# A change to a kernel

A Trainium2 kernel in Tile for eight cores. Each change is traced through the code before it is run; then its result is given, and at the end why.

## The inputs

From the reference program:

~~~python
kernel_name = 'mk_sandwich_d1_jaxref_r8_123417'
~~~

The reference program's inputs, by name, type and shape, before any split over the cores:

~~~text
L0_attn_X: bfloat16 [2, 1024, 128]
L0_attn_Wq: bfloat16 [128, 128]
L0_attn_Wv: bfloat16 [128, 128]
L0_attn_q_norm_w: bfloat16 [16, 8]
L0_attn_v_norm_w: bfloat16 [16, 8]
L0_ffn_Wqkv: bfloat16 [6, 128, 3072]
L0_ffn_q_scale: bfloat16 [6, 64]
L0_ffn_k_scale: bfloat16 [6, 64]
L0_ffn_Wo: bfloat16 [6, 1024, 128]
L0_ffn_ln_g: bfloat16 [6, 128]
L0_ffn_ln_b: bfloat16 [6, 128]
L0_ffn_W1: bfloat16 [6, 128, 682]
L0_ffn_b1: bfloat16 [6, 682]
L0_ffn_W2: bfloat16 [6, 341, 128]
L0_ffn_b2: bfloat16 [6, 128]
~~~

## The kernel

This version passes the check below. Parts that the changes do not touch are left out, as marked.

~~~python
import math
import ml_dtypes
import numpy as np
import concourse.bass as bass
from concourse import mybir
BF = mybir.dt.bfloat16
F32 = mybir.dt.float32
ALU = mybir.AluOpType
ACTF = mybir.ActivationFunctionType
AX = mybir.AxisListType
NCORES = 8
DEPTH = 6
T = 256
HALO = 32
NP = 8
INNER = 341
SET_EXP = "natural_log_exp_and_others"
SET_GELU = "gelu_and_others"
C24 = float(2.0**24)
def input_shard_spec():
    return {"L0_attn_X": ("core_a", ("core_b", "hbm"), None)}
def _consts():
    p = np.arange(128)
# ... lines 24 to 27 left out
    base = (half + 0.4 * 64) / (1.4 * 64)
    sgn = np.where(d < 32, 1.0, -1.0)
    c = {}
    c["ident"] = np.eye(128)
    c["cmat"] = np.eye(128) - 1.0 / 128
    c["odiv"] = np.full((128, 128), 1.0 / 128)
    c["perm"] = np.eye(128)[p ^ 32]
    c["oblk"] = (p[:, None] // 64 == np.arange(2)[None]).astype(float)
    ow = np.zeros((128, 4, 64))
    for w in range(4):
# ... lines 38 to 43 stand in the diff
        tr = (t - 112.0)[None]
        sc = base[:, None] ** (sign_pow * tr / 16.0)
        ang = theta[:, None] * tr
        return np.stack([np.cos(ang) * sc * mul, np.sin(ang) * sc * sgn[:, None] * mul], 1).reshape(128, -1)
    c["bq"] = tab(np.arange(0.0, T), 1.0, 8.0 * 4096)
    c["bk"] = tab(np.arange(-HALO * 1.0, T), -1.0, 4096.0)
    NEG = -1.0e30
    i = (p % 32)[:, None]
    kk = np.arange(64)[None]
    c["msA"] = np.where((kk >= i) & (kk <= i + 32), 0.0, NEG)
    kt = (p % 64)[:, None]
    it = np.arange(32)[None]
    mt = np.where((kt >= it) & (kt <= it + 32), 0.0, NEG)
    c["mtA"] = np.repeat(mt[:, None], 4, 1).reshape(128, 128)
    off, cols, arrs = {}, 0, []
    for k, v in c.items():
        off[k] = (cols, v.shape[1])
        cols += v.shape[1]
        arrs.append(v)
    main = np.concatenate(arrs, 1).astype(ml_dtypes.bfloat16)
    ms_first = np.where((p[:, None] < 32) & (kk < 32), NEG, c["msA"])
    mt_first = np.repeat(mt[:, None], 4, 1)
    mt_first[:, 0] = np.where(kt < 32, NEG, mt_first[:, 0])
    rank = []
    for r in range(NCORES):
        first = r % 4 == 0
        ms = ms_first if first else c["msA"]
        mtb = mt_first.reshape(128, 128) if first else c["mtA"]
        flag = np.full((128, 1), 0.0 if first else 1.0)
        pm = np.zeros((128, 8))
        for q in range(NCORES):
            if q // 4 == r // 4 and q < r:
                pm[:, q] = 1.0
# ... lines 77 to 82 stand in the diff
    V, S, G, PE = nc.vector, nc.scalar, nc.gpsimd, nc.tensor
    main_np, off, rank_np, identf_np = _consts()
    main_d = nc.inline_tensor(main_np, name="cmain")
    rank_d = nc.inline_tensor(rank_np, name="crank")
    identf_d = nc.inline_tensor(identf_np, name="cidentf")
    NM = main_np.shape[1]
    NR = rank_np.shape[2]
    groups = [list(range(NCORES))]
# ... lines 91 to 100 stand in the diff
        x0 = cp.tile([128, 2, 128], BF, name="x0")
        nc.sync.dma_start(out=x0[:], in_=ins["L0_attn_X"].rearrange("o (t p) d -> p (o t) d", p=128))
        cm = cp.tile([128, NM], BF, name="cm")
        nc.scalar.dma_start(out=cm[:], in_=main_d[:, :])
        wqv = cp.tile([128, 2, 128], BF, name="wqv")
        nc.sync.dma_start(out=wqv[:, 0, :], in_=ins["L0_attn_Wq"][:, :])
        nc.sync.dma_start(out=wqv[:, 1, :], in_=ins["L0_attn_Wv"][:, :])
        qvw = cp.tile([128, 2, 128], BF, name="qvw")
        nc.sync.dma_start(out=qvw[:, 0, :], in_=ins["L0_attn_q_norm_w"].rearrange("h d -> (h d)").partition_broadcast(128))
        nc.sync.dma_start(out=qvw[:, 1, :], in_=ins["L0_attn_v_norm_w"].rearrange("h d -> (h d)").partition_broadcast(128))
        rk = cp.tile([128, NR], BF, name="rk")
        nc.sync.dma_start(out=rk[:], in_=rank_d[bass.ds(pid_s, 1), :, :].rearrange("o p f -> p (o f)"))
        identf = cp.tile([128, 128], F32, name="identf")
        nc.sync.dma_start(out=identf[:], in_=identf_d[:, :])
        NV = 11 * 128
        rows = cp.tile([DEPTH, NV], BF, name="rows")
        G.memset(rows[:], 0.0)
# ... lines 118 to 125 left out
        wqkv, wo, w1, w2 = [], [], [], []
        for i in range(DEPTH):
            a = wp.tile([128, 3072], BF, name=f"wqkv{i}")
# ... lines 129 to 140 left out
        def C(k, lo=0, hi=None):
            o, n = off[k]
            return cm[:, o + lo : o + (n if hi is None else hi)]
        ident = C("ident")
        msB = rk[:, 0:64]
        mtB = rk[:, 64:192]
        eps = cp.tile([128, 2], F32, name="eps")
# ... lines 148 to 151 left out
        flag = rkf[:, 0:1]
        pm = rkf[:, 1:9]
        pre = [S.preload_act_table_set(SET_EXP)]
        def nosync(a, b, why="table order"):
            tc.add_manual_dep(a.ins, b.ins.name, mybir.DependencyInfo(mybir.DependencyClass.NoSync, mybir.DependencyReason.DATA), reason=why)
        def expact(*a, **k):
            r = S.activation(*a, **k)
            nosync(r, pre[0])
            return r
        def rsqrt(out, in_, scale=1.0, bias=None, tmp_shape=None, tag="rs"):
            t = sp.tile(tmp_shape, F32, name="rst" + tag)
            expact(t[:], in_, ACTF.Ln, scale=scale, **({} if bias is None else {"bias": bias}))
            expact(out, t[:], ACTF.Exp, scale=-0.5)
        vt = cp.tile([128, 11, DEPTH], F32, name="vt")
        vps = pp.tile([128, 11, 8], BF, name="vps", tag="ps")
# ... lines 167 to 169 left out
        def layernorm_nat(src, dst, mv_name):
            mv = sp.tile([128, 2, 2], F32, name="mv" + mv_name)
            for t in range(2):
                st = sp.tile([128, 6], F32, name="st" + mv_name)
                V.bn_stats(st[:], src[t])
                V.bn_aggr(mv[:, t, :], st[:])
            rs = sp.tile([128, 2, 1], F32, name="rs" + mv_name)
            rsqrt(rs[:], mv[:, :, 1:2], bias=eps[:, 0:1], tmp_shape=[128, 2, 1], tag="ln")
            for t in range(2):
                V.tensor_scalar(dst[t], src[t], mv[:, t, 0:1], rs[:, t, :], op0=ALU.subtract, op1=ALU.mult)
        kn = cp.tile([128, 2, 128], BF, name="kn")
        layernorm_nat([x0[:, t, :] for t in range(2)], [kn[:, t, :] for t in range(2)], "a")
        tps = pp.tile([128, 4, 128], BF, name="tps", tag="ps")
        for t in range(2):
            PE.transpose(tps[:, t, :], kn[:, t, :], ident)
            PE.transpose(tps[:, 2 + t, :], wqv[:, t, :], ident)
        tsb = cp.tile([128, 4, 128], BF, name="tsb")
        S.copy(tsb[:], tps[:])
        qvn = cp.tile([128, 2, 256], BF, name="qvn")
        qv = ps("qv")
        for t in range(2):
            PE.matmul(qv[:, 256 * t : 256 * t + 256], tsb[:, t, :], tsb[:, 2:4, :], start=True, stop=True)
        sq = sp.tile([128, 512], F32, name="sq0")
        S.square(sq[:], qv[:])
        ss0 = sp.tile([128, 64], F32, name="ss0")
        V.tensor_reduce(ss0[:], sq[:].rearrange("p (g e) -> p g e", e=8), axis=AX.X, op=ALU.add)
        rr0 = sp.tile([128, 64], F32, name="rr0")
        rsqrt(rr0[:], ss0[:], scale=0.125, bias=eps[:, 1:2], tmp_shape=[128, 64], tag="rms")
        qvf = sp.tile([128, 512], F32, name="qvf")
        V.tensor_tensor(qvf[:].rearrange("p (g e) -> p g e", e=8), qv[:].rearrange("p (g e) -> p g e", e=8), rr0[:].unsqueeze(2).to_broadcast([128, 64, 8]), op=ALU.mult)
        V.tensor_tensor(qvn[:], qvf[:].rearrange("p (t c) -> p t c", t=2), qvw[:].rearrange("p a b -> p (a b)").unsqueeze(1).to_broadcast([128, 2, 256]), op=ALU.mult)
        sps = ps("sps")
        for t in range(2):
            PE.matmul(sps[:, 128 * t : 128 * t + 128], kn[:, t, :], qvn[:, t, 128:256], start=True, stop=True)
        bmA = C("bm")
        sm = sp.tile([128, 2, 16, 8], F32, name="sm")
        V.tensor_tensor(sm[:], sps[:, 0:256].rearrange("p (t h e) -> p t h e", t=2, e=8), bmA.unsqueeze(1).unsqueeze(3).to_broadcast([128, 2, 16, 8]), op=ALU.mult)
# ... lines 207 to 218 stand in the diff
        qT = cp.tile([128, 2, 128], BF, name="qT")
        S.copy(qT[:], qtp[:])
        oloc = cp.tile([128, 2, 128], F32, name="oloc")
        for t in range(2):
            kv = sp.tile([128, 16, 8, 8], BF, name="kv")
            V.tensor_tensor(
                kv[:],
                kn[:, t, :].rearrange("p (h d) -> p h d", d=8).unsqueeze(3).to_broadcast([128, 16, 8, 8]),
                qvn[:, t, 128:256].rearrange("p (h e) -> p h e", e=8).unsqueeze(2).to_broadcast([128, 16, 8, 8]),
                op=ALU.mult,
            )
            for hh in range(2):
                cs = ps("cs")
                PE.matmul(cs[:], C("tri"), kv[:, 8 * hh : 8 * hh + 8].rearrange("p h d e -> p (h d e)"), start=True, stop=True)
                pr = sp.tile([128, 64, 8], F32, name="pr")
                V.tensor_tensor(pr[:], cs[:].rearrange("p (g e) -> p g e", e=8), qvn[:, t, 64 * hh : 64 * hh + 64].unsqueeze(2).to_broadcast([128, 64, 8]), op=ALU.mult)
                V.tensor_reduce(
                    oloc[:, t, 64 * hh : 64 * hh + 64].rearrange("p (h e) -> p h e", e=8),
                    pr[:].rearrange("p (h d) e -> p h e d", d=8),
                    axis=AX.X,
                    op=ALU.add,
                )
        gm = sp.tile([128, 8, 8], F32, name="gm")
        V.tensor_tensor(gm[:], gath[:], pm.unsqueeze(2).to_broadcast([128, 8, 8]), op=ALU.mult)
        car = sp.tile([128, 2, 8], F32, name="car")
        V.tensor_reduce(car[:, 0, :], gm[:].rearrange("p r e -> p e r"), axis=AX.X, op=ALU.add)
        V.tensor_tensor(car[:, 1, :], car[:, 0, :], sc[:, 0, :], op=ALU.add)
        cb = sp.tile([128, 2, 16, 8], BF, name="cb")
        V.tensor_tensor(cb[:], bmA.unsqueeze(1).unsqueeze(3).to_broadcast([128, 2, 16, 8]), car[:].unsqueeze(2).to_broadcast([128, 2, 16, 8]), op=ALU.mult)
        ocp = ps("ocp")
        for t in range(2):
            PE.matmul(ocp[:, 128 * t : 128 * t + 128], qT[:, t, :], cb[:, t].rearrange("p h e -> p (h e)"), start=True, stop=True)
        osum = sp.tile([128, 2, 128], F32, name="osum")
        V.tensor_tensor(osum[:], ocp[:, 0:256].rearrange("p (t c) -> p t c", t=2), oloc[:], op=ALU.add)
        oln = sp.tile([128, 2, 128], F32, name="oln")
        layernorm_nat([osum[:, t, :] for t in range(2)], [oln[:, t, :] for t in range(2)], "b")
        x1 = cp.tile([128, 2, 128], F32, name="x1")
        V.tensor_tensor(x1[:], oln[:], x0[:], op=ALU.add)
        xin = sp.tile([128, 2, 128], F32, name="xin")
        layernorm_nat([x1[:, t, :] for t in range(2)], [xin[:, t, :] for t in range(2)], "c")
        xtp = ps("xtp")
        for t in range(2):
# ... lines 261 to 508 stand in the diff
~~~

## The check

Each version is built for the chip and then run in the instruction-level simulator with its race detector on. The run must end, and the outputs must be finite and agree with the reference within bounds. A version can fail by a data race, a semaphore race, a deadlock, NaN or inf, wrong values, a read of memory that it has not written, or a refusal by the build. The simulator fills memory that was never written with NaN and refuses most reads of bytes that still belong to an earlier tile. Tile gives a tile its slot at its first write; tiles of one tag take their slots in the order in which the code first writes them, while other ready work may be reordered; a deadlock over slots is found when the kernel is built.

## Change 1, to the kernel above

~~~diff
--- before.py
+++ after.py
@@ -38,6 +38,14 @@
         ow[32 * w : 32 * w + 32, w, :] = 1.0
     c["ow"] = ow.reshape(128, 256)
     c["ndelta"] = -(p[:, None] % 32 == np.arange(32)[None]).astype(float)
+    s16 = np.zeros((128, 8, 16))
+    sbt = np.zeros((128, 8, 128))
+    for j in range(8):
+        for par in range(2):
+            s16[64 * par : 64 * par + 64, j, 2 * j + par] = 1.0
+            sbt[2 * j + par, j, 64 * par : 64 * par + 64] = 1.0
+    c["s16"] = s16.reshape(128, 128)
+    c["sbt"] = sbt.reshape(128, 1024)
     c["tri"] = (p[:, None] <= p[None]).astype(float)
     c["bm"] = (p[:, None] // 8 == np.arange(16)[None]).astype(float)
     def tab(t, sign_pow, mul):
@@ -77,6 +85,91 @@
         rank.append(np.concatenate([ms, mtb, flag, pm, np.zeros((128, 1))], 1))
     rank = np.stack(rank).astype(ml_dtypes.bfloat16)
     return main, off, rank, np.eye(128, dtype=np.float32)
+HOP = 170
+class _Val:
+    def __init__(self, tag=None, ap=None):
+        self.tag, self.ap, self.writers, self.refs, self.slot = tag, ap, [], 0, None
+class _Op:
+    __slots__ = ("eng", "cost", "fn", "deps", "succ", "vals", "prio", "left", "ready", "fin", "mode", "idx")
+class _Sched:
+    def __init__(self, slots):
+        self.ops, self.slots = [], slots
+    def op(self, eng, cost, fn, r=(), w=(), after=(), mode=0):
+        o = _Op()
+        o.eng, o.cost, o.fn, o.mode, o.idx = eng, cost, fn, mode, len(self.ops)
+        o.deps, o.succ, o.vals = set(), [], list(dict.fromkeys([*r, *w]))
+        for v in r:
+            o.deps.update(v.writers)
+        for v in w:
+            if v.tag is not None:
+                o.deps.update(v.writers)
+            v.writers.append(o)
+        o.deps.update(after)
+        for v in o.vals:
+            v.refs += 1
+        self.ops.append(o)
+        return o
+    def run(self):
+        for o in self.ops:
+            for d in o.deps:
+                d.succ.append(o)
+        for o in reversed(self.ops):
+            o.prio = o.cost + max([s.prio + (HOP if s.eng != o.eng else 0) for s in o.succ], default=0)
+            o.left, o.ready = len(o.deps), 0.0
+        free = {k: [(0.0, t) for t in v] for k, v in self.slots.items()}
+        lastref = {}
+        efree, emode = {}, {}
+        ready = [o for o in self.ops if not o.left]
+        done = 0
+        while done < len(self.ops):
+            best = None
+            cand = []
+            for o in ready:
+                t = max(o.ready, efree.get(o.eng, 0.0))
+                if o.mode != emode.get(o.eng, 0):
+                    t += 60
+                ok = True
+                for v in o.vals:
+                    if v.tag is not None and v.slot is None:
+                        if not free[v.tag]:
+                            ok = False
+                            break
+                        t = max(t, min(free[v.tag], key=lambda x: x[0])[0])
+                if ok:
+                    cand.append((t, o))
+            assert cand, "no schedulable operation: " + str([(k, len(v)) for k, v in free.items() if not v])
+            tmin = {}
+            for t, o in cand:
+                tmin[o.eng] = min(tmin.get(o.eng, 1e18), t)
+            eng = min(tmin, key=tmin.get)
+            t, o = max(((t, o) for t, o in cand if o.eng == eng and t <= tmin[eng] + 60), key=lambda x: (x[1].prio, -x[1].idx))
+            ready.remove(o)
+            for v in o.vals:
+                if v.tag is not None and v.slot is None:
+                    k = min(range(len(free[v.tag])), key=lambda q: free[v.tag][q][0])
+                    v.slot = free[v.tag].pop(k)[1]
+                    v.ap = v.slot
+            o.fn()
+            o.fin = t + o.cost
+            efree[o.eng] = o.fin
+            emode[o.eng] = o.mode
+            for v in o.vals:
+                v.refs -= 1
+                if v.tag is not None:
+                    lastref[id(v)] = max(lastref.get(id(v), 0.0), o.fin)
+                    if v.refs == 0:
+                        free[v.tag].append((lastref[id(v)] + HOP, v.slot))
+            for s in o.succ:
+                s.left -= 1
+                s.ready = max(s.ready, o.fin + (HOP if s.eng != o.eng else 0))
+                if not s.left:
+                    ready.append(s)
+            done += 1
+        return max(efree.values())
+def _act(n):
+    return 93 + 0.77 * n
+def _dve(n, fast=False):
+    return 68 + (0.52 if fast else 1.04) * n
 def kernel(tc, ins, outs):
     from contextlib import ExitStack
     nc = tc.nc
@@ -91,10 +184,25 @@
     with ExitStack() as es:
         cp = es.enter_context(tc.sbuf_pool(name="cp", bufs=1))
         wp = es.enter_context(tc.sbuf_pool(name="wp", bufs=1))
-        sp = es.enter_context(tc.sbuf_pool(name="sp", bufs=2))
-        pp = es.enter_context(tc.psum_pool(name="pp", bufs=8))
+        sp = es.enter_context(tc.sbuf_pool(name="sp", bufs=1))
+        es1 = es.enter_context(ExitStack())
+        pp = es1.enter_context(tc.psum_pool(name="pp", bufs=8))
         def ps(name="ps", dt=F32, n=512):
             return pp.tile([128, n], dt, name=name, tag="ps")
+        gath = cp.tile([128, 8, 8], F32, name="gath")
+        evx = [cp.tile([128, 8, 33], BF, name=f"evx{i}") for i in range(DEPTH)]
+        evy = [cp.tile([128, 8, 2], BF, name=f"evy{i}") for i in range(DEPTH)]
+        eo = cp.tile([128, 8, 256], BF, name="eo")
+        cc = es.enter_context(
+            tc.collective(
+                replica_groups=groups,
+                shared_outs=[gath[:], eo[:]] + [e[:] for e in evx] + [e[:] for e in evy],
+                sems=2 + 2 * DEPTH,
+            )
+        )
+        def gather(dst, src, k):
+            inc = cc.remote_dma_broadcast_einops(dst, src, remote_sem=cc.sems[k], repeat="R p f -> S p R f")
+            cc.wait_inc(cc.sems[k], inc, acquire=[dst])
         pid_s = nc.sync.partition_id()
         pid_v = nc.vector.partition_id()
         prev_v = nc.vector.snap((pid_v + 7) % 8)
@@ -207,12 +315,9 @@
         sc = cp.tile([128, 3, 8], F32, name="sc")
         V.tensor_reduce(sc[:, 0:2, :], sm[:].rearrange("p t h e -> p t e h"), axis=AX.X, op=ALU.add)
         V.tensor_tensor(sc[:, 2, :], sc[:, 0, :], sc[:, 1, :], op=ALU.add)
-        gath = cp.tile([128, 8, 8], F32, name="gath")
         send0 = cp.tile([128, 8], F32, name="send0")
         V.tensor_copy(send0[:], sc[:, 2, :])
-        with tc.collective(replica_groups=groups, shared_outs=[gath[:]], sems=1) as cc:
-            inc = cc.remote_dma_broadcast_einops(gath[:], send0[:], remote_sem=cc.sems[0], repeat="R p f -> S p R f")
-            cc.wait_inc(cc.sems[0], inc, acquire=[gath[:]])
+        gather(gath[:], send0[:], 0)
         qtp = pp.tile([128, 2, 128], BF, name="qtp", tag="ps")
         for t in range(2):
             PE.transpose(qtp[:, t, :], qvn[:, t, 0:128], ident)
@@ -261,248 +366,320 @@
             PE.transpose(xtp[:, 128 * t : 128 * t + 128], xin[:, t, :], identf[:])
         XT = sp.tile([128, T], F32, name="XT")
         V.tensor_copy(XT[:], xtp[:, 0:256])
-        last_gelu = [None]
-        def exchange_x(XT, i):
-            hx = sp.tile([128, 33], BF, name="hx")
-            V.tensor_copy(hx[:], XT[:, T - 33 : T])
-            ev = cp.tile([128, 8, 33], BF, name=f"evx{i}")
-            with tc.collective(replica_groups=groups, shared_outs=[ev[:]], sems=1) as cc:
-                inc = cc.remote_dma_broadcast_einops(ev[:], hx[:], remote_sem=cc.sems[0], repeat="R p f -> S p R f")
-                cc.wait_inc(cc.sems[0], inc, acquire=[ev[:]])
-            return ev
-        def exchange_y(YT, i):
-            hy = sp.tile([128, 2], BF, name="hy")
-            V.tensor_copy(hy[:], YT[:, T - 2 : T])
-            ev = cp.tile([128, 8, 2], BF, name=f"evy{i}")
-            with tc.collective(replica_groups=groups, shared_outs=[ev[:]], sems=1) as cc:
-                inc = cc.remote_dma_broadcast_einops(ev[:], hy[:], remote_sem=cc.sems[0], repeat="R p f -> S p R f")
-                cc.wait_inc(cc.sems[0], inc, acquire=[ev[:]])
-            return ev
-        def write_shift(XS, base, XT, lo, hi):
-            S.copy(XS[0:64, base + lo : base + hi], XT[0:64, lo:hi])
-            n = hi + 1 if hi < T else hi
-            V.tensor_copy(XS[64:128, base + lo + 1 : base + n], XT[64:128, lo : n - 1])
+        XT0 = cp.tile([128, T], F32, name="XT0")
+        V.tensor_copy(XT0[:], xtp[:, 0:256])
+        b1c = cp.tile([128, 6, DEPTH], F32, name="b1c")
+        lnb = cp.tile([128, DEPTH], BF, name="lnb")
+        V.tensor_copy(lnb[:], vt[:, 7, :])
+        CH = [128, 128, 85]
+        fb = pp.tile([128, 512], F32, name="fb", tag="ps")
+        V.memset(fb[:, 0 : 6 * DEPTH], 0.0)
         for i in range(DEPTH):
-            evx = exchange_x(XT, i)
-            XS = sp.tile([128, HALO + T], BF, name="XS")
-            write_shift(XS, HALO, XT, 128, T)
-            write_shift(XS, HALO, XT, 0, 128)
-            qtab = sp.tile([128, 2, T], BF, name="qtab")
-            ktab = sp.tile([128, 2, HALO + T], BF, name="ktab")
-            G.tensor_scalar(qtab[:], C("bq").rearrange("p (a t) -> p a t", a=2), vt[:, 9, i : i + 1], None, op0=ALU.mult)
-            G.tensor_scalar(ktab[:], C("bk").rearrange("p (a t) -> p a t", a=2), vt[:, 10, i : i + 1], None, op0=ALU.mult)
-            V.tensor_scalar(XS[0:64, 0:32], evx[0:64, bass.ds(prev_v, 1), 1:33].rearrange("p o f -> p (o f)"), flag[0:64], None, op0=ALU.mult)
-            V.tensor_scalar(XS[64:128, 0:33], evx[64:128, bass.ds(prev_v, 1), 0:33].rearrange("p o f -> p (o f)"), flag[64:128], None, op0=ALU.mult)
-            KH = sp.tile([128, NP, HALO + T], BF, name="KH")
-            QH = sp.tile([128, NP, T], BF, name="QH")
-            def qk(kind, lo, n):
+            for c in range(6):
+                n = CH[c % 3]
+                o = 341 * (c // 3) + 128 * (c % 3)
+                PE.matmul(fb[0:n, 6 * i + c : 6 * i + c + 1], w1[i][:, o : o + n], lnb[:, i : i + 1], start=True, stop=True, skip_group_check=True)
+            G.tensor_scalar(w1[i][:], w1[i][:], vt[:, 6, i : i + 1], None, op0=ALU.mult)
+        w1g = w1
+        V.tensor_tensor(b1c[:], fb[:, 0 : 6 * DEPTH].rearrange("p (i c) -> p c i", c=6), vt[:, 0:6, :], op=ALU.add)
+        es1.close()
+        pb = es.enter_context(tc.psum_pool(name="pb", bufs=1))
+        banks = [pb.tile([128, 512], F32, name=f"bank{k}") for k in range(8)]
+        def many(tag, n, shape, dt=BF):
+            return [cp.tile(shape, dt, name=f"{tag}_{k}") for k in range(n)]
+        sch = _Sched(
+            {
+                "ps": banks,
+                "qb": many("qb", 6, [128, 512]),
+                "sq": many("sq", 8, [128, 512]),
+                "t12": many("t12", 8, [128, 2, 512]),
+                "ssb": many("ssb", 4, [128, 128], F32),
+                "lt": many("lt", 4, [128, 128], F32),
+                "rn": many("rn", 4, [128, 128]),
+                "rbs": many("rbs", 5, [128, 512]),
+                "m": many("m", 3, [128, 8], F32),
+                "dm": many("dm", 4, [128, 8, 32]),
+                "pt": many("pt", 4, [128, 4, 4, 32]),
+                "rd": many("rd", 4, [128, 8]),
+                "oT": many("oT", 4, [128, 512]),
+                "csq": many("csq", 2, [128, T]),
+                "rst": many("rst", 2, [128, T], F32),
+                "rsf": many("rsf", 2, [128, T], F32),
+                "xn": many("xn", 2, [128, T]),
+                "gl": many("gl", 3, [128, T], F32),
+                "hT": many("hT", 2, [128, 3, T]),
+                "tab": many("tab", 2, [128, 2 * T + 2 * HALO + 2 * T]),
+            }
+        )
+        op = sch.op
+        Val = _Val
+        XSt = many("XS", 2, [128, HALO + T + 2])
+        YSt = many("YS", 2, [128, T + 2])
+        XTt = many("XT", 2, [128, T], F32)
+        YTt = many("YT", 2, [128, T], F32)
+        KHt = many("KH", 2, [128, NP, HALO + T])
+        QHt = many("QH", 2, [128, NP, T])
+        V2t = many("V2", 3, [128, 4, NP, 64])
+        for t_ in XSt:
+            G.memset(t_[0:64, HALO + T : HALO + T + 2], 0.0)
+        for t_ in YSt:
+            G.memset(t_[0:64, T : T + 2], 0.0)
+            V.memset(t_[64:128, T : T + 2], 0.0)
+        def layer(i, XT, vXT):
+            XS, YS, YT, KH, QH, XN = XSt[i % 2], YSt[i % 2], YTt[i % 2], KHt[i % 2], QHt[i % 2], XTt[i % 2]
+            vXSa, vXSb, vh = Val(), Val(), Val()
+            op("ACT", _act(T), lambda: S.copy(XS[0:64, HALO : HALO + T], XT[0:64, :]), r=[vXT], w=[vXSa])
+            op("DVE", 200, lambda: V.tensor_copy(XS[64:128, HALO + 1 : HALO + T + 1], XT[64:128, :]), r=[vXT], w=[vXSb])
+            vev = Val()
+            op("POOL", 100, lambda: None, r=[vXSa, vXSb], w=[vev])
+            vev2 = Val()
+            def sendx():
+                gather(evx[i][:], XS[:, HALO + T - HALO : HALO + T + 1], 2 + 2 * i)
+            op("POOL", 60, sendx, r=[vXSa, vXSb], w=[vev])
+            op("NET", 1500, lambda: None, r=[vev], w=[vev2])
+            def halo():
+                V.tensor_scalar(XS[0:64, 0:32], evx[i][0:64, bass.ds(prev_v, 1), 0:32].rearrange("p o f -> p (o f)"), flag[0:64], None, op0=ALU.mult)
+                V.tensor_scalar(XS[64:128, 0:33], evx[i][64:128, bass.ds(prev_v, 1), 0:33].rearrange("p o f -> p (o f)"), flag[64:128], None, op0=ALU.mult)
+            op("DVE", 250, halo, r=[vev2], w=[vh])
+            tab = Val("tab")
+            def mktab():
+                G.tensor_scalar(tab.ap[:, 0 : 2 * T], C("bq"), vt[:, 9, i : i + 1], None, op0=ALU.mult)
+                G.tensor_scalar(tab.ap[:, 2 * T :], C("bk"), vt[:, 10, i : i + 1], None, op0=ALU.mult)
+            op("POOL", 3200, mktab, w=[tab])
+            vH = {}
+            def qk(kind, lo, n, xdeps, g):
                 wofs = 0 if kind == "q" else 1024
-                tab_ = qtab if kind == "q" else ktab
                 tb = 0 if kind == "q" else HALO
                 dst = QH if kind == "q" else KH
                 hp = min(512 // n, NP)
+                N = hp * n
                 rhs = XS[:, HALO + lo : HALO + lo + n]
-                ss = pp.tile([128, 16], F32, name="ss", tag="ps")
-                t12s = []
+                ss = Val("ps")
+                us = []
                 for h0 in range(0, NP, hp):
-                    pj = ps("pj")
-                    pjv = pj[:, 0 : hp * n]
-                    for j in range(hp):
-                        c0 = wofs + 128 * (h0 + j)
-                        PE.matmul(pj[:, j * n : j * n + n], wqkv[i][:, c0 : c0 + 128], rhs, start=True, stop=True)
-                    qb = sp.tile([128, hp, n], BF, name=f"qb{n}", bufs=4)
-                    S.copy(qb[:], pjv.rearrange("p (j n) -> p j n", n=n))
-                    sqb = sp.tile([128, hp, n], BF, name=f"sqb{n}", bufs=4)
-                    G.tensor_tensor(sqb[:], qb[:], qb[:], op=ALU.mult)
-                    t12 = sp.tile([128, 2, hp, n], BF, name=f"t12{n}", bufs=4)
-                    V.tensor_tensor(
-                        t12[:],
-                        qb[:].unsqueeze(1).to_broadcast([128, 2, hp, n]),
-                        tab_[:, :, tb + lo : tb + lo + n].unsqueeze(2).to_broadcast([128, 2, hp, n]),
-                        op=ALU.mult,
-                    )
-                    t12s.append(t12)
-                    for j in range(hp):
-                        PE.matmul(ss[0:n, 2 * (h0 + j) : 2 * (h0 + j) + 2], sqb[:, j, :], C("oblk"), start=True, stop=True)
-                ssb = sp.tile([128, 16], F32, name="ssb", bufs=4)
-                V.tensor_scalar(ssb[0:n], ss[0:n], 1e-24, None, op0=ALU.max)
-                rn = sp.tile([128, 16], BF, name="rn", bufs=4)
-                lt = sp.tile([128, 16], F32, name="lt", bufs=4)
-                expact(lt[0:n], ssb[0:n], ACTF.Ln, scale=C24)
-                expact(rn[0:n], lt[0:n], ACTF.Exp, scale=-0.5)
-                for hi_, h0 in enumerate(range(0, NP, hp)):
-                    rb = ps("rb")
-                    for j in range(hp):
+                    pj, qb, sq, t12 = Val("ps"), Val("qb"), Val("sq"), Val("t12")
+                    def proj(pj=pj, h0=h0):
+                        for j in range(hp):
+                            c0 = wofs + 128 * (h0 + j)
+                            PE.matmul(pj.ap[:, j * n : j * n + n], wqkv[i][:, c0 : c0 + 128], rhs, start=True, stop=True)
+                    op("PE", hp * max(56, 0.43 * n), proj, r=xdeps, w=[pj])
+                    op("ACT", _act(N), lambda qb=qb, pj=pj: S.copy(qb.ap[:, 0:N], pj.ap[:, 0:N]), r=[pj], w=[qb])
+                    op("POOL", 2.1 * N + 50, lambda qb=qb, sq=sq: G.tensor_tensor(sq.ap[:, 0:N], qb.ap[:, 0:N], qb.ap[:, 0:N], op=ALU.mult), r=[qb], w=[sq])
+                    def mt12(t12=t12, qb=qb):
+                        if kind == "q":
+                            tv = tab.ap[:, 0 : 2 * T].rearrange("p (a t) -> p a t", a=2)
+                        else:
+                            tv = tab.ap[:, 2 * T :].rearrange("p (a t) -> p a t", a=2)
+                        V.tensor_tensor(
+                            t12.ap[:, :, 0:N].rearrange("p a (j n) -> p a j n", n=n),
+                            qb.ap[:, 0:N].rearrange("p (j n) -> p j n", n=n).unsqueeze(1).to_broadcast([128, 2, hp, n]),
+                            tv[:, :, tb + lo : tb + lo + n].unsqueeze(2).to_broadcast([128, 2, hp, n]),
+                            op=ALU.mult,
+                        )
+                    op("DVE", _dve(2 * N, True), mt12, r=[qb, tab], w=[t12])
+                    def mss(sq=sq, h0=h0):
+                        for j in range(hp):
+                            jj = h0 + j
+                            PE.matmul(ss.ap[0:16, 0:n], C("s16", 16 * jj, 16 * jj + 16), sq.ap[:, j * n : j * n + n], start=(jj == 0), stop=(jj == NP - 1), skip_group_check=True)
+                    op("PE", hp * max(56, 0.43 * n), mss, r=[sq], w=[ss])
+                    us.append((h0, t12))
+                ssb, lt, rn = Val("ssb"), Val("lt"), Val("rn")
+                op("DVE", _dve(n), lambda: V.tensor_scalar(ssb.ap[0:16, 0:n], ss.ap[0:16, 0:n], 1e-24, None, op0=ALU.max), r=[ss], w=[ssb])
+                op("ACT", _act(n), lambda: expact(lt.ap[0:16, 0:n], ssb.ap[0:16, 0:n], ACTF.Ln, scale=C24), r=[ssb], w=[lt])
+                op("ACT", _act(n), lambda: expact(rn.ap[0:16, 0:n], lt.ap[0:16, 0:n], ACTF.Exp, scale=-0.5), r=[lt], w=[rn])
+                for h0, t12 in us:
+                    rb, rbs, rot = Val("ps"), Val("rbs"), Val("ps")
+                    def mrb(rb=rb, h0=h0):
+                        for j in range(hp):
+                            jj = h0 + j
+                            PE.matmul(rb.ap[:, j * n : j * n + n], C("sbt", 128 * jj, 128 * jj + 128)[0:16], rn.ap[0:16, 0:n], start=True, stop=True)
+                    op("PE", hp * max(56, 0.43 * n), mrb, r=[rn], w=[rb])
+                    e = op("ACT", _act(N), lambda rb=rb, rbs=rbs: S.copy(rbs.ap[:, 0:N], rb.ap[:, 0:N]), r=[rb], w=[rbs])
+                    def mrot(rot=rot, t12=t12):
+                        PE.matmul(rot.ap[:, 0:N], ident, t12.ap[:, 0, 0:N], start=True, stop=False)
+                        PE.matmul(rot.ap[:, 0:N], C("perm"), t12.ap[:, 1, 0:N], start=False, stop=True)
+                    op("PE", 0.86 * N, mrot, r=[t12, rbs], w=[rot])
+                    vo = Val()
+                    def fin(rot=rot, rbs=rbs, h0=h0):
+                        V.tensor_tensor(
+                            dst[:, h0 : h0 + hp, tb + lo : tb + lo + n],
+                            rot.ap[:, 0:N].rearrange("p (j n) -> p j n", n=n),
+                            rbs.ap[:, 0:N].rearrange("p (j n) -> p j n", n=n),
+                            op=ALU.mult,
+                        )
+                    op("DVE", _dve(N), fin, r=[rot, rbs], w=[vo])
+                    vH.setdefault(g, []).append(vo)
+            xd = [vXSa, vXSb]
+            qk("k", 128, 128, xd, "kA")
+            qk("q", 128, 128, xd, "qA")
+            qk("k", 0, 128, [*xd, vh], "kB")
+            qk("q", 0, 128, [*xd, vh], "qB")
+            qk("k", -HALO, HALO, [vh], "kh")
+            wv = wqkv[i][:, 2048:3072].rearrange("p (j a d) -> p j a d", a=2, d=64)
+            def vproj(ph, V2):
+                vs = []
+                for w in range(4):
+                    vp, vv = Val("ps"), Val()
+                    c0 = 128 * ph + 32 * w
+                    def mv(vp=vp, c0=c0):
                         for par in range(2):
-                            h = 2 * (h0 + j) + par
-                            PE.matmul(rb[64 * par : 64 * par + 64, j * n : j * n + n], rn[0:n, h : h + 1].to_broadcast([n, 64]), ident[0:n, 0:n], start=True, stop=True)
-                    rbs = sp.tile([128, hp * n], BF, name=f"rbs{n}", bufs=4)
-                    S.copy(rbs[:], rb[:, 0 : hp * n])
-                    rot = ps("rot")
-                    t12 = t12s[hi_]
-                    PE.matmul(rot[:, 0 : hp * n], ident, t12[:, 0].rearrange("p j n -> p (j n)"), start=True, stop=False)
-                    PE.matmul(rot[:, 0 : hp * n], C("perm"), t12[:, 1].rearrange("p j n -> p (j n)"), start=False, stop=True)
-                    V.tensor_tensor(
-                        dst[:, h0 : h0 + hp, tb + lo : tb + lo + n],
-                        rot[:, 0 : hp * n].rearrange("p (j n) -> p j n", n=n),
-                        rbs[:].rearrange("p (j n) -> p j n", n=n),
-                        op=ALU.mult,
-                    )
-            def vproj(ph):
-                v2 = sp.tile([128, 4, NP, 64], BF, name="v2")
-                wv = wqkv[i][:, 2048:3072].rearrange("p (j a d) -> p j a d", a=2, d=64)
-                for w in range(4):
-                    c0 = 128 * ph + 32 * w
-                    vp = ps("vp")
-                    for par in range(2):
-                        PE.matmul(vp[64 * par : 64 * par + 64, :], XS[:, c0 : c0 + 64], wv[:, :, par, :], start=True, stop=True)
-                    S.copy(v2[:, w].rearrange("p j d -> p (j d)"), vp[:])
-                return v2
-            def attn(ph, v2):
+                            PE.matmul(vp.ap[64 * par : 64 * par + 64, :], XS[:, c0 : c0 + 64], wv[:, :, par, :], start=True, stop=True)
+                    op("PE", 440, mv, r=xd if c0 > 32 else [*xd, vh], w=[vp])
+                    op("ACT", _act(512), lambda vp=vp, w=w: S.copy(V2[:, w].rearrange("p j d -> p (j d)"), vp.ap[:]), r=[vp], w=[vv])
+                    vs.append(vv)
+                return vs
+            def attn(ph, V2, vs, qd, kd):
                 q0 = 128 * ph
                 ms = C("msA") if ph else msB
-                mt = (C("mtA") if ph else mtB).rearrange("p (w t) -> p w t", w=4)
-                m = sp.tile([128, 8, 2], F32, name="m")
+                mt = C("mtA") if ph else mtB
+                dms = []
                 for par in range(2):
-                    s_ = ps("s")
-                    PE.matmul(s_[:], ident, ms.unsqueeze(1).to_broadcast([128, 8, 64]), start=True, stop=False, skip_group_check=True)
-                    for j in range(NP):
-                        for w in range(4):
-                            PE.matmul(
-                                s_[32 * w : 32 * w + 32, 64 * j : 64 * j + 64],
-                                QH[64 * par : 64 * par + 64, j, q0 + 32 * w : q0 + 32 * w + 32],
-                                KH[64 * par : 64 * par + 64, j, q0 + 32 * w : q0 + 32 * w + 64],
-                                start=False,
-                                stop=True,
-                                skip_group_check=True,
-                            )
-                    V.tensor_reduce(m[:, :, par], s_[:].rearrange("p (j k) -> p j k", k=64), axis=AX.X, op=ALU.max)
-                dm = sp.tile([128, 2, 8, 32], BF, name="dm")
-                G.tensor_tensor(
-                    dm[:].rearrange("p a j t -> p j a t"),
-                    m[:].unsqueeze(3).to_broadcast([128, 8, 2, 32]),
-                    C("ndelta").unsqueeze(1).unsqueeze(1).to_broadcast([128, 8, 2, 32]),
-                    op=ALU.mult,
-                )
-                pt = sp.tile([128, 8, 4, 32], BF, name="pt")
-                for wb in range(2):
-                    st = ps("st")
-                    stv = st[:].rearrange("p (w j t) -> p w j t", w=2, j=8)
-                    PE.matmul(st[:], ident, mt[:, 2 * wb : 2 * wb + 2].unsqueeze(2).to_broadcast([128, 2, 8, 32]), start=True, stop=False, skip_group_check=True)
-                    for w in range(2):
-                        for par in range(2):
-                            PE.matmul(
-                                st[64 * par : 64 * par + 64, 256 * w : 256 * w + 256],
-                                C("ow", 64 * (2 * wb + w), 64 * (2 * wb + w) + 64),
-                                dm[:, par].rearrange("p j t -> p (j t)"),
-                                start=False,
-                                stop=False,
-                                skip_group_check=True,
-                            )
-                    for w in range(2):
-                        ww = 2 * wb + w
+                    s_, m, dm = Val("ps"), Val("m"), Val("dm")
+                    def msc(s_=s_, par=par):
+                        PE.matmul(s_.ap[:], ident, ms.unsqueeze(1).to_broadcast([128, 8, 64]), start=True, stop=False, skip_group_check=True)
                         for j in range(NP):
-                            for par in range(2):
+                            for w in range(4):
                                 PE.matmul(
-                                    stv[64 * par : 64 * par + 64, w, j, :],
-                                    KH[64 * par : 64 * par + 64, j, q0 + 32 * ww : q0 + 32 * ww + 64],
-                                    QH[64 * par : 64 * par + 64, j, q0 + 32 * ww : q0 + 32 * ww + 32],
+                                    s_.ap[32 * w : 32 * w + 32, 64 * j : 64 * j + 64],
+                                    QH[64 * par : 64 * par + 64, j, q0 + 32 * w : q0 + 32 * w + 32],
+                                    KH[64 * par : 64 * par + 64, j, q0 + 32 * w : q0 + 32 * w + 64],
                                     start=False,
                                     stop=True,
                                     skip_group_check=True,
                                 )
-                    expact(pt[:, :, 2 * wb : 2 * wb + 2, :].rearrange("p j w t -> p w j t"), stv, ACTF.Exp)
-                den = pp.tile([128, 16], F32, name="den", tag="ps")
-                for j in range(NP):
-                    PE.matmul(den[:, 2 * j : 2 * j + 2], pt[:, j].rearrange("p w t -> p (w t)"), C("oblk"), start=True, stop=True)
-                rd = sp.tile([128, 16], F32, name="rd")
-                V.reciprocal(rd[:], den[:])
-                rdb = sp.tile([128, 16], BF, name="rdb")
-                V.tensor_copy(rdb[:], rd[:])
-                oT = sp.tile([128, 8, 128], BF, name="oT")
-                for jb in range(2):
-                    rb = ps("rb2")
-                    for j in range(4):
-                        for par in range(2):
-                            h = 2 * (4 * jb + j) + par
-                            PE.matmul(rb[64 * par : 64 * par + 64, 128 * j : 128 * j + 128], rdb[:, h : h + 1].to_broadcast([128, 64]), ident, start=True, stop=True)
-                    rbs = sp.tile([128, 512], BF, name="rbs2")
-                    S.copy(rbs[:], rb[:])
-                    ov = ps("ov")
-                    for j in range(4):
+                    op("PE", 560, msc, r=[*qd, *kd], w=[s_], mode=1)
+                    op("DVE", 598, lambda s_=s_, m=m: V.tensor_reduce(m.ap[:], s_.ap[:].rearrange("p (j k) -> p j k", k=64), axis=AX.X, op=ALU.max), r=[s_], w=[m])
+                    def mdm(m=m, dm=dm):
+                        G.tensor_tensor(
+                            dm.ap[:],
+                            m.ap[:].unsqueeze(2).to_broadcast([128, 8, 32]),
+                            C("ndelta").unsqueeze(1).to_broadcast([128, 8, 32]),
+                            op=ALU.mult,
+                        )
+                    op("POOL", 560, mdm, r=[m], w=[dm])
+                    dms.append(dm)
+                yp = Val("ps")
+                for u in range(2):
+                    st, pt = Val("ps"), Val("pt")
+                    def mst(st=st, u=u):
+                        stv = st.ap[:].rearrange("p (j w t) -> p j w t", j=4, w=4)
+                        PE.matmul(st.ap[:], ident, mt.unsqueeze(1).to_broadcast([128, 4, 128]), start=True, stop=False, skip_group_check=True)
                         for w in range(4):
                             for par in range(2):
                                 PE.matmul(
-                                    ov[64 * par : 64 * par + 64, 128 * j + 32 * w : 128 * j + 32 * w + 32],
-                                    v2[64 * par : 64 * par + 64, w, 4 * jb + j, :],
-                                    pt[64 * par : 64 * par + 64, 4 * jb + j, w, :],
-                                    start=True,
-                                    stop=True,
+                                    stv[64 * par : 64 * par + 64, :, w, :],
+                                    C("ow", 64 * w, 64 * w + 64),
+                                    dms[par].ap[:, 4 * u : 4 * u + 4, :],
+                                    start=False,
+                                    stop=False,
                                     skip_group_check=True,
                                 )
-                    V.tensor_tensor(oT[:, 4 * jb : 4 * jb + 4, :].rearrange("p j t -> p (j t)"), ov[:], rbs[:], op=ALU.mult)
-                yp = pp.tile([128, 128], F32, name="yp", tag="ps")
-                for j in range(NP):
-                    PE.matmul(yp[:], wo[i][:, j, :], oT[:, j, :], start=(j == 0), stop=(j == NP - 1))
-                V.tensor_tensor(YT[:, q0 : q0 + 128], yp[:], XT[:, q0 : q0 + 128], op=ALU.add)
-            YT = sp.tile([128, T], F32, name="YT")
-            YS = sp.tile([128, T], BF, name="YS")
-            qk("k", 128, 128)
-            qk("k", 0, 128)
-            qk("q", 128, 128)
-            v2 = vproj(1)
-            attn(1, v2)
-            evy = exchange_y(YT, i)
-            write_shift(YS, 0, YT, 128, T)
-            qk("k", -32, 32)
-            qk("q", 0, 128)
-            v2 = vproj(0)
-            attn(0, v2)
-            write_shift(YS, 0, YT, 0, 128)
-            V.tensor_scalar(YS[64:128, 0:1], evy[64:128, bass.ds(prev_v, 1), 1:2].rearrange("p o f -> p (o f)"), flag[64:128], None, op0=ALU.mult)
-            cps = ps("cps")
-            PE.matmul(cps[:, 0:T], C("cmat"), YS[:], start=True, stop=True)
-            csq = sp.tile([128, T], BF, name="csq")
-            S.square(csq[:], cps[:, 0:T])
-            vps_ = ps("vps")
-            PE.matmul(vps_[:, 0:T], C("odiv"), csq[:], start=True, stop=True)
-            rs = sp.tile([128, T], F32, name="rsf")
-            rsqrt(rs[:], vps_[:, 0:T], bias=eps[:, 0:1], tmp_shape=[128, T], tag="ffn")
-            xh = sp.tile([128, T], F32, name="xh")
-            V.tensor_tensor(xh[:], cps[:, 0:T], rs[:], op=ALU.mult)
-            xn = sp.tile([128, T], BF, name="xn")
-            V.tensor_scalar(xn[:], xh[:], vt[:, 6, i : i + 1], vt[:, 7, i : i + 1], op0=ALU.mult, op1=ALU.add)
-            hT = sp.tile([128, 3, T], BF, name="hT")
-            CH = [128, 128, 85]
+                        for w in range(4):
+                            for j in range(4):
+                                for par in range(2):
+                                    PE.matmul(
+                                        stv[64 * par : 64 * par + 64, j, w, :],
+                                        KH[64 * par : 64 * par + 64, 4 * u + j, q0 + 32 * w : q0 + 32 * w + 64],
+                                        QH[64 * par : 64 * par + 64, 4 * u + j, q0 + 32 * w : q0 + 32 * w + 32],
+                                        start=False,
+                                        stop=True,
+                                        skip_group_check=True,
+                                    )
+                    op("PE", 1000, mst, r=[*dms, *qd, *kd], w=[st], mode=1)
+                    op("ACT", _act(512), lambda st=st, pt=pt: expact(pt.ap[:].rearrange("p j w t -> p (j w t)"), st.ap[:], ACTF.Exp), r=[st], w=[pt])
+                    den, rd, rb, rbs, ov, oT = Val("ps"), Val("rd"), Val("ps"), Val("rbs"), Val("ps"), Val("oT")
+                    def mden(den=den, pt=pt):
+                        for j in range(4):
+                            PE.matmul(den.ap[:, 2 * j : 2 * j + 2], pt.ap[:, j].rearrange("p w t -> p (w t)"), C("oblk"), start=True, stop=True)
+                    op("PE", 100, mden, r=[pt], w=[den])
+                    def mrd(den=den, rd=rd):
+                        with nc.allow_low_precision("probability weights are bf16"):
+                            V.reciprocal(rd.ap[:], den.ap[:, 0:8])
+                    op("DVE", 115, mrd, r=[den], w=[rd])
+                    def mrb(rb=rb, rd=rd):
+                        for j in range(4):
+                            for par in range(2):
+                                PE.matmul(rb.ap[64 * par : 64 * par + 64, 128 * j : 128 * j + 128], rd.ap[:, 2 * j + par : 2 * j + par + 1].to_broadcast([128, 64]), ident, start=True, stop=True)
+                    op("PE", 440, mrb, r=[rd], w=[rb])
+                    op("ACT", _act(512), lambda rb=rb, rbs=rbs: S.copy(rbs.ap[:], rb.ap[:]), r=[rb], w=[rbs])
+                    def mav(ov=ov, pt=pt, u=u):
+                        for j in range(4):
+                            for w in range(4):
+                                for par in range(2):
+                                    PE.matmul(
+                                        ov.ap[64 * par : 64 * par + 64, 128 * j + 32 * w : 128 * j + 32 * w + 32],
+                                        V2[64 * par : 64 * par + 64, w, 4 * u + j, :],
+                                        pt.ap[64 * par : 64 * par + 64, j, w, :],
+                                        start=True,
+                                        stop=True,
+                                        skip_group_check=True,
+                                    )
+                    op("PE", 700, mav, r=[pt, *vs], w=[ov], mode=1)
+                    op("DVE", _dve(512), lambda oT=oT, ov=ov, rbs=rbs: V.tensor_tensor(oT.ap[:], ov.ap[:], rbs.ap[:], op=ALU.mult), r=[ov, rbs], w=[oT])
+                    def mwo(oT=oT, u=u):
+                        for j in range(4):
+                            PE.matmul(yp.ap[:, 0:128], wo[i][:, 4 * u + j, :], oT.ap[:, 128 * j : 128 * j + 128], start=(u + j == 0), stop=(u + j == 4), skip_group_check=True)
+                    op("PE", 240, mwo, r=[oT], w=[yp])
+                vy = Val()
+                op("DVE", _dve(128), lambda: V.tensor_tensor(YT[:, q0 : q0 + 128], yp.ap[:, 0:128], XT[:, q0 : q0 + 128], op=ALU.add), r=[yp], w=[vy])
+                vys = Val()
+                op("ACT", _act(128), lambda: S.copy(YS[0:64, q0 : q0 + 128], YT[0:64, q0 : q0 + 128]), r=[vy], w=[vys])
+                op("DVE", 140, lambda: V.tensor_copy(YS[64:128, q0 + 1 : q0 + 129], YT[64:128, q0 : q0 + 128]), r=[vy], w=[vys])
+                return vy, vys
+            VA, VB = V2t[(2 * i) % 3], V2t[(2 * i + 1) % 3]
+            vA = vproj(1, VA)
+            vyA, vysA = attn(1, VA, vA, vH["qA"], vH["kA"] + vH["kB"])
+            vs1, vs2 = Val(), Val()
+            op("POOL", 60, lambda: gather(evy[i][:], YS[:, T : T + 2], 3 + 2 * i), r=[vysA], w=[vs1])
+            op("NET", 1500, lambda: None, r=[vs1], w=[vs2])
+            vB = vproj(0, VB)
+            vyB, vysB = attn(0, VB, vB, vH["qB"], vH["kB"] + vH["kh"])
+            vyh = Val()
+            op("DVE", 90, lambda: V.tensor_scalar(YS[64:128, 0:1], evy[i][64:128, bass.ds(prev_v, 1), 0:1].rearrange("p o f -> p (o f)"), flag[64:128], None, op0=ALU.mult), r=[vs2], w=[vyh])
+            cps, csq, vps, rst, rsf, xn = Val("ps"), Val("csq"), Val("ps"), Val("rst"), Val("rsf"), Val("xn")
+            op("PE", 110, lambda: PE.matmul(cps.ap[:, 0:T], C("cmat"), YS[:, 0:T], start=True, stop=True), r=[vysA, vysB, vyh], w=[cps])
+            op("ACT", _act(T), lambda: S.square(csq.ap[:], cps.ap[:, 0:T]), r=[cps], w=[csq])
+            op("PE", 110, lambda: PE.matmul(vps.ap[:, 0:T], C("odiv"), csq.ap[:], start=True, stop=True), r=[csq], w=[vps])
+            op("ACT", _act(T) + 90, lambda: expact(rst.ap[:], vps.ap[:, 0:T], ACTF.Ln, bias=eps[:, 0:1]), r=[vps], w=[rst])
+            op("ACT", _act(T), lambda: expact(rsf.ap[:], rst.ap[:], ACTF.Exp, scale=-0.5), r=[rst], w=[rsf])
+            op("DVE", _dve(T), lambda: V.tensor_tensor(xn.ap[:], cps.ap[:, 0:T], rsf.ap[:], op=ALU.mult), r=[cps, rsf], w=[xn])
+            hT, zp, lastg = Val("hT"), Val("ps"), None
             for c in range(3):
                 n = CH[c]
-                gp = ps("gp")
-                PE.matmul(gp[0:n, 0:T], w1[i][:, 341 + 128 * c : 341 + 128 * c + n], xn[:], start=True, stop=True)
-                gl = sp.tile([128, T], F32, name="gl")
-                lg = S.activation(gl[0:n], gp[0:n, 0:T], ACTF.Gelu, bias=vt[0:n, 3 + c, i : i + 1])
-                ap_ = ps("ap")
-                PE.matmul(ap_[0:n, 0:T], w1[i][:, 128 * c : 128 * c + n], xn[:], start=True, stop=True)
-                V.scalar_tensor_tensor(hT[0:n, c, :], ap_[0:n, 0:T], vt[0:n, c, i : i + 1], gl[0:n], op0=ALU.add, op1=ALU.mult)
-            pre[0] = S.preload_act_table_set(SET_EXP)
-            nosync(pre[0], lg)
-            zp = ps("zp")
-            for c in range(3):
-                n = CH[c]
-                PE.matmul(zp[:, 0:T], w2[i][0:n, c, :], hT[0:n, c, :], start=(c == 0), stop=(c == 2))
-            XT = sp.tile([128, T], F32, name="XT")
-            V.scalar_tensor_tensor(XT[:], zp[:, 0:T], vt[:, 8, i : i + 1], YT[:], op0=ALU.add, op1=ALU.add)
-        otp = ps("otp")
-        for t in range(2):
-            PE.transpose(otp[:, 128 * t : 128 * t + 128], XT[:, 128 * t : 128 * t + 128], identf[:])
+                ga, gl = Val("ps"), Val("gl")
+                def mg(ga=ga, c=c, n=n):
+                    PE.matmul(ga.ap[0:n, 0:T], w1g[i][:, 341 + 128 * c : 341 + 128 * c + n], xn.ap[:], start=True, stop=True)
+                    PE.matmul(ga.ap[0:n, T : 2 * T], w1g[i][:, 128 * c : 128 * c + n], xn.ap[:], start=True, stop=True)
+                op("PE", 220, mg, r=[xn], w=[ga])
+                def mgl(ga=ga, gl=gl, c=c, n=n):
+                    lg[0] = S.activation(gl.ap[0:n], ga.ap[0:n, 0:T], ACTF.Gelu, bias=b1c[0:n, 3 + c, i : i + 1])
+                lastg = op("ACT", _act(T) + 90, mgl, r=[ga], w=[gl])
+                vhc = Val()
+                op("DVE", _dve(T) + 90, lambda ga=ga, gl=gl, c=c, n=n: V.scalar_tensor_tensor(hT.ap[0:n, c, :], ga.ap[0:n, T : 2 * T], b1c[0:n, c, i : i + 1], gl.ap[0:n], op0=ALU.add, op1=ALU.mult), r=[ga, gl], w=[vhc, hT])
+                op("PE", 110, lambda c=c, n=n: PE.matmul(zp.ap[:, 0:T], w2[i][0:n, c, :], hT.ap[0:n, c, :], start=(c == 0), stop=(c == 2)), r=[vhc, hT], w=[zp])
+            def reload():
+                pre[0] = S.preload_act_table_set(SET_EXP)
+                nosync(pre[0], lg[0])
+            if i < DEPTH - 1 or True:
+                rl = op("ACT", 1283, reload, after=[lastg])
+            vXN = Val()
+            op("DVE", _dve(T) + 60, lambda: V.scalar_tensor_tensor(XN[:], zp.ap[:, 0:T], vt[:, 8, i : i + 1], YT[:], op0=ALU.add, op1=ALU.add), r=[zp, vyA, vyB], w=[vXN])
+            return XN, vXN, rl
+        lg = [None]
+        XTc, vXT = XT0, Val()
+        for i in range(DEPTH):
+            XTc, vXT, _ = layer(i, XTc, vXT)
+        sch.run()
+        xt_last = XTc
+        otp = banks[0]
+        for t in range(2):
+            PE.transpose(otp[:, 128 * t : 128 * t + 128], xt_last[:, 128 * t : 128 * t + 128], identf[:])
         xo = sp.tile([128, 2, 128], F32, name="xo")
         V.tensor_copy(xo[:].rearrange("p t d -> p (t d)"), otp[:, 0:256])
         yo = sp.tile([128, 2, 128], F32, name="yo")
         layernorm_nat([xo[:, t, :] for t in range(2)], [yo[:, t, :] for t in range(2)], "d")
         ob = cp.tile([128, 256], BF, name="ob")
         V.tensor_tensor(ob[:], yo[:].rearrange("p t d -> p (t d)"), x1[:].rearrange("p t d -> p (t d)"), op=ALU.add)
-        eo = cp.tile([128, 8, 256], BF, name="eo")
-        with tc.collective(replica_groups=groups, shared_outs=[eo[:]], sems=1) as cc:
-            inc = cc.remote_dma_broadcast_einops(eo[:], ob[:], remote_sem=cc.sems[0], repeat="R p f -> S p R f")
-            cc.wait_inc(cc.sems[0], inc, acquire=[eo[:]])
+        gather(eo[:], ob[:], 1)
         od = outs[0].rearrange("b l d -> (b l) d").rearrange("(r t p) d -> p r t d", r=8, t=2, p=128)
         nc.sync.dma_start(out=od, in_=eo[:].rearrange("p r (t d) -> p r t d", t=2))
~~~

### Trace

1. Hunks in order.
- `_consts`: adds `s16` (128 columns) and `sbt` (1024 columns) to `cm`.
- `_Sched`: a build-time list scheduler that hands out fixed tiles and calls `o.fn()` in its chosen order.
- Pools: `sp` goes to bufs=1, and `pp` moves under `es1`. One collective holds `gath`, `eo`, `evx`, `evy` and 14 semaphores.
- First gather: uses `cc.sems[0]`.
- Layer body: XS is 290 wide, YS 258, `pb` has eight banks, LayerNorm gamma and beta are folded into `w1` and `b1c`, and attention is split by `u`. The tail uses `banks[0]` and `sems[1]`.

2. Constants. `s16[64*par.., j, 2*j+par]` sums one head half into row 2j+par. In `mss` the stationary operand is [128,16], the moving one [128,n], and the output `ss.ap[0:16, 0:n]`. `start=(jj == 0)` fires once over jj=0..7. The second group (h0=4) must come after the first, and `o.deps.update(v.writers)` for a tagged write orders it. `sbt` rows 0..15 spread row 2j+par back over 64 partitions, and `[0:16]` matches `rn.ap[0:16, 0:n]`. Rows 16 and up of `rn` are never read.

3. Does emission order hide a read before its write? Tile derives dependencies from traced order, so each `op` must name its producers, directly or through a chain of other ops. `qk("k", 128)` reads XS 160..287, which excludes the halo. `qk("k", 0)` reads 32..159, whose lower-half column 32 is halo, and `vh` is listed. `vproj` lists `vh` for c0=0 and c0=32 (`c0 > 32` is false) and omits it at c0=64, where columns 64..127 hold no halo. Attention ph=1 reads KH 128..287, covered by kA (160..287) and kB (32..159). Attention ph=0 reads KH 0..159, covered by kh and kB. Every reader lists its writers.

4. Halo indices. `sendx` sends XS columns 256..288. The upper half holds XT 224..255 plus column 288, which `G.memset(t_[0:64, HALO + T : HALO + T + 2], 0.0)` writes. The lower half is shifted by one: column 256 is XT[223] and column 288 is XT[255]. The receiver takes upper 0:32 (224..255) and lower 0:33 (223..255), as the removed `1:33` and `0:33` did. For Y, lower column 256 is YT[255], and column 0 of `evy` replaces the old column 1. YS column 257 and both upper pad columns are memset, so no unwritten byte is sent.

5. Buffers across layers. XS, YS, KH, QH, YT and XT alternate by `i % 2`, V2 by three. Layer 1 starts from `vXN` of layer 0, which needs `zp`, `vyA` and `vyB`, hence all of layer 0's attention. Layer 0 uses V2 slots 0,1; layer 1 uses 2,0; layer 2 uses 1,2, each after the previous users were emitted. The last layer reads XTt[0] and writes XTt[1], and `xt_last` is that tile. `mktab` has no producer, so it can run a layer ahead; two `tab` slots and falling priority give layers 0 and 1 first.

6. Slot hand-back. `v.refs` counts each op once through `dict.fromkeys`, and a slot returns when the last user has been emitted. The next writer is then traced later, so Tile orders the reuse.

7. Can `assert cand` fire? t12 needs nine groups per layer against eight slots. With eight held, at least three two-group calls have both halves, so `rot` can follow. `ps` has eight banks shared by pj, ss, rb, rot, vp, s_, st, den, ov and yp. A pj bank is freed by a copy into one of six `qb`; qb is freed by the square and t12 operations. The hold-and-wait pairs are ss waiting for its second pj, ov waiting for `rbs`, and yp waiting for u=1. These pages of code show no forced cycle, but the whole greedy order cannot be formed by hand; a small risk stays.

8. PSUM flags. `yp` uses `start=(u + j == 0)`: true only at u=0, j=0. `stop=(u + j == 4)` is met only at u=1, j=3. `ga` takes two `start=True` matmuls in one bank; the second clears the first's bits but not its data, as the Trainium skill's PSUM page states, and nothing accumulates afterwards. The `st` bias matmul starts all 512 columns on 128 partitions, so later strided adds find their bits set. Row tiles in `mst` and `mav` pair par with output quadrants 64*par, so different row tiles do not meet in one bank and quadrant. Gelu on ScalarE and the DVE read of `ga` are ordered through `gl`.

9. Layout of the new `st`. The order is (j,w,t); the mask [128,(w t)] is broadcast over four j, `dms[par]` slice 4u..4u+3 lands at `[:, :, w, :]`, and `pt.ap[:, j]` gives 128 queries in (w t) order for `den`. `rd` column 2j+par is consumed with the same index. The bf16 reciprocal is wrapped in `allow_low_precision`. GpSimd reads `qb`, `m`, `vt`, constant tables and `w1`, all SBUF.

10. FFN folding. `fb` matmuls read the unscaled `w1[i]`, and the GpSimd scaling is traced after them. Offsets are 0,128,256 and 341,469,597, the last with n=85. Rows 85..127 of the 85-wide columns come from `V.memset(fb...)`. `b1c` is W^T beta + b1 in order c,i, and gelu takes 3+c. This is algebraically the removed affine, with one bf16 rounding moved and one added, that of the scaled `w1`.

11. Collectives. Each gather has its own semaphore: 0, 1, 2+2i, 3+2i, the last being 13 of 14. Each `evx`/`evy` is written once, so a fast core cannot overwrite a live buffer. Each send precedes its wait in the same traced order on all cores. Activation tables: `reload` is placed after `lastg`, and the next layer's Ln needs data reached through that gelu.

12. SBUF in bytes, padding to 32. cp fixed tiles 27,232; scheduler tiles 68,064; the XS to V2 lists 36,096; wp 6 x 10,336 = 62,016, taking shapes from use; sp 17,376. The total is 210,784 against about 208 KiB, leaving about 2,000. The allocations in the left-out lines are not shown beyond those inferred from use, so this is tight but not exceeded on the printed lines.

13. `sp` at bufs=1: `st`, `kv` and `pr` repeat in loops, and each earlier tile is fully read by an instruction that does not need the next one, so no slot cycle forms. `es1.close()` comes after `b1c` has read `fb`, before `pb` takes the banks.

14. Weighing. No certain fault appears. The residual risks are the SBUF margin (H) and a scheduler dead end at build. The riskiest new access is the sent XS column 288 in the upper half, closed by `G.memset(t_[0:64, HALO + T : HALO + T + 2], 0.0)`. The forecast is a pass.

Verdict before the run: it passes the check (chance of passing: 77 in 100).

### Result

The version passed the check.

## Why change 1 passed

A near version read memory that it had not written, or went out of bounds:

~~~text
concourse.bass_interp.WorkerFailure: Worker process crashed during simulation: 1 (exit code 1), 2 (exit code 1), 3 (exit code 1), 4 (exit code 1), 5 (exit code 1), 6 (exit code 1), 7 (exit code 1), 8 (exit code 1)
Worker 1 raised RuntimeError: Attempt to read data for sbuf tensor XS_0_486 (id: 172) accessed memory that's partially uninitialized
(The other workers' errors are in this exception's `raised`, and on stderr.)
~~~

From that version to this one:

~~~diff
--- before.py
+++ after.py
@@ -525,5 +525,5 @@
                         for par in range(2):
                             PE.matmul(vp.ap[64 * par : 64 * par + 64, :], XS[:, c0 : c0 + 64], wv[:, :, par, :], start=True, stop=True)
-                    op("PE", 440, mv, r=xd if c0 else [*xd, vh], w=[vp])
+                    op("PE", 440, mv, r=xd if c0 > 32 else [*xd, vh], w=[vp])
                     op("ACT", _act(512), lambda vp=vp, w=w: S.copy(V2[:, w].rearrange("p j d -> p (j d)"), vp.ap[:]), r=[vp], w=[vv])
                     vs.append(vv)
~~~

The list scheduler chooses the order in which instructions are traced, and for an untagged buffer such as XS it knows only the producers named in `r=` or `after=`. A read of XS that omits `vh` may be traced before `halo`. Tile then finds no earlier write to wait for.

XS is written in two shifted halves. `XS[0:64, HALO : HALO + T]` starts at column 32, but `XS[64:128, HALO + 1 : HALO + T + 1]` starts at 33. Column 32 of partitions 64 to 127 therefore comes only from `halo`, through `XS[64:128, 0:33]`. `vproj` reads `XS[:, c0 : c0 + 64]`: 0..63 at c0=0, 32..95 at c0=32, 64..127 at c0=64. The first two need `vh`, and `r=xd if c0 > 32 else [*xd, vh]` names it for exactly those.

The near version had `r=xd if c0 else [*xd, vh]`, which dropped `vh` at c0=32. Its message reports a read of `XS_0_486` that is "partially uninitialized". One missing column in half the partitions fits that, and layer 0 is the first user of `XS_0`. The message does not name the reader, but the line changes the dependencies of the c0=32 projection alone, and every other reader of XS names `vh` or reads no halo column, so that projection is the reader. The rule comes from the code and the message. A stale halo in a reused XS buffer was not run.

On a chip. No chip run of this version is shown, and a pass in the simulator leaves that open.

The trace in hindsight. The forecast was right. Step 3 decided it: it placed column 32 of the lower half in the halo and noted `vh` for c0=0 and c0=32. One sentence of it is false: "Every reader lists its writers". The YT add reads XT under `r=[yp]` only; `vXT` is reached through the chain behind `yp`.

Step 14 ranked XS column 288 as the riskiest access; the near run points to column 32.

Step 12's sum recounts to 210,784 with about 2,000 left, but it rests partly on left-out allocations. Step 7's lists are incomplete: cps, vps, ga and zp also take `ps` banks, cps keeps its bank while vps takes one, and `rbs` is held while rot waits for a bank. Step 7 left the slot dead end open. The passing build settles both for this version. Step 11 shows Ln after the gelu, not after `reload`; the pass does not show which order was traced.

To carry over. Where a build-time scheduler orders instructions by declared reads, compute the exact columns each loop trip reads against what each writer covers, per partition half, and test the dependency condition at the trip that overlaps by a single column.
